# A change to a kernel

A Trainium2 kernel in raw Bass. Each change is traced through the code before it is run; then its result is given, and at the end why.

## The inputs

From the reference program:

~~~python
kernel_name = 'mk_decoder_postln_d1_seqx_r4_33bc7c'
~~~

The reference program's inputs, by name, type and shape:

~~~text
x: float32 [16, 256, 256]
ctx_2048: float32 [16, 77, 512]
L0_attn_Wqkv: float32 [256, 768]
L0_attn_Wproj: float32 [256, 256]
L0_attn_bproj: float32 [256]
L0_xattn_w_qkv: float32 [768, 256]
L0_xattn_w_proj: float32 [256, 256]
L0_xattn_b_proj: float32 [256]
L0_ffn_router_w: float32 [8, 256]
L0_ffn_router_b: float32 [8]
L0_ffn_gate_w: float32 [8, 1024, 256]
L0_ffn_up_w: float32 [8, 1024, 256]
L0_ffn_down_w: float32 [8, 256, 1024]
~~~

## The kernel

This version passes the check below. Parts that the changes do not touch are left out, as marked.

~~~python
import concourse.bass as bass
from concourse import mybir
from contextlib import ExitStack
B, N, C, H, D = 16, 256, 256, 16, 16
NCTX = 77
BAND = 8
P = 128
TT = N // P
KT = C // P
WIN = P + BAND
W0 = [0, N - WIN]
NK = N + NCTX
EPS = 1e-5
SCALE = float(D) ** -0.5
NE, F = 8, 1024
FM = F // P
TM = 384
TMT = TM // P
WDQ = 4
NTILE = (2 * B * N + NE * (TM - 1)) // TM
CAP = B * N + TM
SPARE = NE * CAP
NSLOT = SPARE + TM
LEVELS = (B * N + TM - 1) // TM
NTOK = B * N // P
UNITS, HU = 4, 4
PAIRS = UNITS // 2
MASKED = -1e30
# ... lines 29 to 38 stand in the diff
    def since(self, n):
        return self.low >= n
    def before(self, n):
        return self.high < n
def steps(eng, body, total=B, front=4, back=2, chain=None, per_pair=0, lanes=2):
    for s in range(front):
        body(Step(s, s % lanes, s // lanes, s, s))
    turns = (total - front - back) // lanes
    start = chain.at if chain else 0
    with eng.Fori(0, turns) as i:
        if chain:
            chain.at, chain.inside = i * per_pair + start, 0
        for par in range(lanes):
            body(Step(i * lanes + (front + par), par, i + front // lanes, front + par, total - back - lanes + par))
        if chain:
            assert chain.inside == per_pair, chain.inside
    if chain:
        chain.at, chain.inside = start + turns * per_pair, None
    for s in range(total - back, total):
        body(Step(s, s % lanes, s // lanes, s, s))
def alone(eng):
    eng.nop(nofuse=True)
class Chain:
    def __init__(self, eng, sem):
        self.eng, self.sem, self.at, self.inside = eng, sem, 0, None
    def mark(self, ins):
        self.at = self.at + 1
        if self.inside is not None:
            self.inside += 1
        ins.then_inc(self.sem, 1)
    def wait(self, apart=False):
        self.eng.wait_ge(self.sem, self.at)
        if apart:
            alone(self.eng)
    def link(self, ins, apart=False):
        self.mark(ins)
        self.wait(apart)
def kept_at(b, plane):
    return 2 - plane if b else plane
def project_first(nc, hbm, kept):
# ... lines 79 to 81 left out
    with ctx:
        def sb(name, shape, dt=fp32):
            return ctx.enter_context(nc.sbuf_tensor(name, shape, dt))
        def sem(name):
            return ctx.enter_context(nc.semaphore(name))
# ... lines 87 to 97 left out
        x_loaded = [sem(f"a_x_loaded{i}") for i in range(2)]
# ... lines 99 to 102 left out
        stored = [sem(f"a_stored{i}") for i in range(2)]
        pool_seq = sem("a_pool_seq")
        block = ctx.enter_context(nc.Block())
        @block.sync
        def _(sp):
# ... lines 108 to 125 left out
            def store(st):
                for b, name in ((0, "q1"), (1, "k1")):
                    sp.wait_ge(low_ready, st.s * 3 + (b + 2))
                    alone(sp)
                    sp.dma_start(hbm[name][bass.ds(st.s, 1)].rearrange("a l (m p) t -> p (a l) m t", p=P),
                                 planes[:, st.par, b].rearrange("p l (m t) -> p l m t", m=KT)
                                 ).then_inc(stored[st.par], 16)
                sp.dma_start(hbm["k2"][bass.ds(st.s, 1), :, :, N:].rearrange("a l (m p) t -> p (a l) m t", p=P),
                             cplanes[:, st.par].rearrange("p l (m t) -> p l m t", m=KT)
                             ).then_inc(stored[st.par], 16)
                sp.wait_ge(v_ready, st.s + 1)
                alone(sp)
                sp.dma_start(hbm["v1"][bass.ds(st.s, 1)].rearrange("a (t p) n -> p (a t) n", p=P),
                             vo[:, st.par].rearrange("p t h d -> p t (h d)")).then_inc(stored[st.par], 16)
# ... lines 140 to 146 left out
        def _(pe):
# ... lines 148 to 168 left out
        def _(act):
# ... lines 170 to 198 left out
        def _(dve):
# ... lines 200 to 217 left out
            const = kept["const"]
# ... lines 219 to 224 left out
        def _(pool):
            chain = Chain(pool, pool_seq)
            chain.link(nc.gpsimd.memset(kept["ks"][ROWS:ROWS + 3], 1.0))
            chain.link(nc.gpsimd.memset(kept["va"][:, :, :, :, D:], 1.0))
            chain.link(nc.gpsimd.memset(kept["onesb"][:], 1.0))
            chain.link(nc.gpsimd.memset(kept["eps"][:], EPS))
            chain.link(nc.gpsimd.memset(kept["count"][:], 0.0))
# ... lines 232 to 241 left out
def load_rest(sp, hbm, kept, cross, s, par):
    which = "2" if cross else "1"
    loaded, va = kept["rest_loaded" + which][par], kept["va"]
# ... lines 245 to 251 left out
def attention(nc, hbm, kept, cross):
    fp32, bf16, i32, u32 = mybir.dt.float32, mybir.dt.bfloat16, mybir.dt.int32, mybir.dt.uint32
    ALU, ACT, AX = mybir.AluOpType, mybir.ActivationFunctionType, mybir.AxisListType
    u = "c_" if cross else "b_"
    keys = NK if cross else N
    x_out = hbm["x2" if cross else "x1"]
# ... lines 258 to 262 left out
    with ctx:
        def sb(name, shape, dt=fp32):
            return ctx.enter_context(nc.sbuf_tensor(u + name, shape, dt))
        def sem(name):
            return ctx.enter_context(nc.semaphore(u + name))
        def bank(name):
            return ctx.enter_context(nc.psum_tensor(u + name, [P, 512], fp32))
# ... lines 270 to 280 left out
        on = sb("on", [P, PAIRS, N])
        wp = kept["wp2" if cross else "wp1"]
        bias = kept["bp2" if cross else "bp1"]
        stats = sb("stats", [P, TT, 6])
        mv = sb("mv", [P, 2, TT, 2])
        lnv = sb("lnv", [P, 2, TT])
# ... lines 287 to 293 stand in the diff
        if cross:
            rw, rb, trib, onesb, iota4 = (kept[n] for n in ("rw", "rb", "trib", "onesb", "iota4"))
# ... lines 296 to 298 left out
            idxf = sb("idxf", [P, TT, 2])
            hot = sb("hot", [P, TT * 2, NE])
            hotb = sb("hotb", [P, TT, NE], bf16)
# ... lines 302 to 308 stand in the diff
            slot = sb("slot", [P, 2, TT * 2], u32)
            base = kept["count"]
# ... lines 311 to 319 left out
        m0, m1 = bank("m0"), bank("m1")
# ... lines 321 to 331 left out
        stats_ready, rstd_ready, xn_ready = sem("stats_ready"), sem("rstd_ready"), sem("xn_ready")
        shift_ready = sem("shift_ready")
        tr_filled, tr_drained = sem("tr_filled"), sem("tr_drained")
        dve_seq, act_seq, pool_seq = sem("dve_seq"), sem("act_seq"), sem("pool_seq")
        x_stored = [sem(f"x_stored{i}") for i in range(2)]
        if cross:
# ... lines 338 to 344 stand in the diff
            high_ready, res_ready = sem("high_ready"), sem("res_ready")
            v_drained, planes_ready = sem("v_drained"), sem("planes_ready")
            p_stored = sem("p_stored")
        block = ctx.enter_context(nc.Block())
# ... lines 349 to 357 left out
        def _(sp):
# ... lines 359 to 367 left out
                load_rest(sp, hbm, kept, cross, 1, 1)
# ... lines 369 to 375 stand in the diff
                for b, name in ((0, "q2"), (1, "k2")):
                    sp.dma_start(hbm[name][bass.ds(st.s, 1), :, :, 0:N].rearrange(
# ... lines 378 to 383 left out
            def step(st):
                more, behind = st.before(B - 2), not st.before(B - 2) and not cross
# ... lines 386 to 425 left out
        def _(pe):
# ... lines 427 to 569 left out
            def step(st):
# ... lines 571 to 634 left out
        def _(act):
            chain = Chain(act, act_seq)
            nc.scalar.preload_act_table_set("natural_log_exp_and_others")
            def probabilities(st, pair):
# ... lines 639 to 641 left out
                for e in range(2):
                    h = pair * 2 + e
                    act.wait_ge(st_filled, st.s * H + (h + 1))
                    nc.scalar.activation(pm[:, g % 2, h % HU], st_bank[e][:, 0:wide], ACT.Exp,
                                         scale=SCALE).then_inc(st_drained, 1)
# ... lines 647 to 655 left out
            def drain_x(st):
# ... lines 657 to 659 left out
                nc.scalar.copy(xnT[:].rearrange("p k t -> p (k t)"), m1[:]).then_inc(tr_drained, 1)
            def high_q(st):
# ... lines 662 to 664 left out
                nc.scalar.copy(planes[:, 0, kept_at(0, 0)], m0[:]).then_inc(high_ready, 1)
            def high_k(st):
                act.wait_ge(k_filled, st.s + 1)
                nc.scalar.copy(planes[:, 1, kept_at(1, 0)], m1[:]).then_inc(high_ready, 1)
# ... lines 669 to 674 left out
            def gates(st):
                act.wait_ge(gap_ready, st.s + 1)
                nc.scalar.activation(egap[:], gap[:], ACT.Exp).then_inc(egap_ready, 1)
            def spread(st):
                act.wait_ge(stats_ready, st.s + 1)
                chain.link(nc.scalar.activation(lnv[:, st.par], mv[:, st.par, :, 1], ACT.Ln, bias=eps[:]))
                nc.scalar.activation(rstd[:, st.par], lnv[:, st.par], ACT.Exp, scale=-0.5).then_inc(rstd_ready, 1)
            def norm(st):
                act.wait_ge(shift_ready, st.s + 1)
                if st.since(2):
                    act.wait_ge(x_stored[st.par], st.half * 16)
# ... lines 686 to 692 stand in the diff
            def step(st):
                for pair in range(H // 2):
                    if pair == 6 and not cross and st.before(B - 1):
                        drain_maxima(Step(st.s + 1, 1 - st.par, st.half + st.par, st.low + 1, st.high + 1))
# ... lines 697 to 709 left out
                if cross and st.before(B - 1):
                    drain_maxima(Step(st.s + 1, 1 - st.par, st.half + st.par, st.low + 1, st.high + 1))
# ... lines 712 to 723 left out
        def _(dve):
# ... lines 725 to 756 left out
            def statistics(st):
                dve.wait_ge(op_filled, st.s + 1)
                alone(dve)
                for t in range(TT):
                    last = nc.vector.bn_stats(stats[:, t], m0[:, t * C:(t + 1) * C])
                chain.mark(last)
# ... lines 763 to 767 left out
            def refine(st, n):
                r, t1, mean, var = rstd[:, st.par], newton[:, st.par], mv[:, st.par, :, 0], mv[:, st.par, :, 1]
                if n == 0:
                    dve.wait_ge(rstd_ready, st.s + 1)
                    if st.since(2):
                        dve.wait_ge(xn_ready, st.s - 1)
                    chain.mark(nc.vector.tensor_tensor(t1, r, r, ALU.mult))
                    return
                chain.wait()
                if n == 1:
                    chain.mark(nc.vector.scalar_tensor_tensor(t1, var, EPS, t1, ALU.add, ALU.mult))
                elif n == 2:
                    chain.mark(nc.vector.tensor_scalar(t1, t1, -0.5, 1.5, ALU.mult, ALU.add))
                elif n == 3:
                    chain.mark(nc.vector.tensor_tensor(t1, t1, r, ALU.mult))
                else:
                    nc.vector.scalar_tensor_tensor(shift[:, st.par], mean, -1.0, t1, ALU.mult, ALU.mult
                                                   ).then_inc(shift_ready, 1)
# ... lines 786 to 795 left out
            def choose(st, n):
                if n == 0:
                    dve.wait_ge(lg_filled, st.s + 1)
                    nc.vector.tensor_tensor(logit[:].rearrange("p t e -> p (t e)"), m0[:, 0:TT * NE],
                                            rb[:].rearrange("p t e -> p (t e)"), ALU.add).then_inc(lg_drained, 1)
# ... lines 801 to 806 left out
                elif n == 2:
                    chain.wait(apart=True)
# ... lines 809 to 811 left out
                elif n == 3:
                    chain.wait()
                    nc.vector.tensor_tensor(gap[:], top[:, :, 1], top[:, :, 0], ALU.subtract).then_inc(gap_ready, 1)
# ... lines 815 to 820 left out
                else:
                    chain.wait()
                    hv = hot[:].rearrange("p (t k) e -> p t k e", t=TT)
                    nc.vector.tensor_tensor(hotb[:], hv[:, :, 0], hv[:, :, 1], ALU.add).then_inc(hot_ready, 1)
            def weights(st, n):
                if n == 0:
                    dve.wait_ge(egap_ready, st.s + 1)
# ... lines 828 to 839 stand in the diff
                    if st.since(1):
                        dve.wait_ge(rk_drained, st.s)
                    chain.mark(nc.vector.tensor_tensor(
# ... lines 843 to 857 left out
                elif n == 3:
                    chain.wait()
                    chain.mark(nc.vector.reduce_sum(slotf[:], pick[:], AX.X))
                else:
# ... lines 862 to 868 stand in the diff
                maximum(first, n)
            for n in range(ahead):
                maximum(Step(1, 1, 0, 1, 1), n)
            def step(st):
# ... lines 873 to 923 left out
        def _(pool):
            chain = Chain(pool, pool_seq)
            def split_maxima(st):
# ... lines 927 to 934 left out
                nc.gpsimd.tensor_tensor(nmp[:, st.par, :, 2], nmr[:, st.par], nmp[:, st.par, :, 1],
                                        ALU.subtract).then_inc(nmp_ready, 1)
            def low(st):
                for b in range(2):
# ... lines 939 to 941 left out
                    alone(pool)
                    chain.link(nc.gpsimd.tensor_copy(planes[:, b, kept_at(b, 1)], res[:, b]))
                    nc.gpsimd.tensor_tensor(planes[:, b, kept_at(b, 2)], res[:, b], planes[:, b, kept_at(b, 1)],
# ... lines 945 to 951 stand in the diff
                        pool.indirect_dma_start(
                            out=hbm["xs"], out_offset=bass.IndirectOffsetOnAxis(
                                ap=slot[:, st.par, 2 * t + k:2 * t + k + 1], axis=0),
                            in_=xn[:, st.par, t], in_offset=None).then_inc(scattered[st.par], 16)
            def add_bias(st):
                pool.wait_ge(rest_loaded[st.par], (st.half + 1) * (3 if cross else 2) * 16)
                alone(pool)
                nc.gpsimd.tensor_tensor(resid[:, st.par], resid[:, st.par], bias[:], ALU.add).then_inc(resid_ready, 1)
            split_maxima(Step(0, 0, 0, 0, 0))
            def step(st):
                add_bias(st)
# ... lines 963 to 969 stand in the diff
                for par in range(2):
                    pool.wait_ge(scattered[par], 64 * B // 2)
# ... lines 972 to 978 stand in the diff
        def sb(name, shape, dt=fp32):
            return ctx.enter_context(nc.sbuf_tensor("e_" + name, shape, dt))
        def sem(name):
            return ctx.enter_context(nc.semaphore("e_" + name))
# ... lines 983 to 994 stand in the diff
        h_hi, h_lo = sb("h_hi", [P, FM, TM], fp32r), sb("h_lo", [P, FM, TM], fp32r)
        cross = sb("cross", [P, 2, C])
        y = sb("y", [P, 2, TMT, C])
        over = sb("over", [P, NE, LEVELS])
        tiles = sb("tiles", [P, NE])
# ... lines 1000 to 1011 stand in the diff
        tail_of = sb("tail_of", [1, NE], i32)
# ... lines 1013 to 1015 left out
        y_bank = [bank(f"y{i}") for i in range(2)]
        t_bank = [bank(f"t{i}") for i in range(2)]
        map_ready, first_padded, padded = sem("map_ready"), sem("first_padded"), sem("padded")
        zeros_set, tail_ready = sem("zeros_set"), sem("tail_ready")
        gu_loaded, wd_loaded = kept["gu_loaded"], kept["wd_loaded"]
        xs_loaded = [sem(f"xs_loaded{i}") for i in range(2)]
        gu_high, gu_split = sem("gu_high"), sem("gu_split")
        wd_high, wd_split = sem("wd_high"), sem("wd_split")
        x_filled, x_high, x_split = sem("x_filled"), sem("x_high"), sem("x_split")
# ... lines 1025 to 1032 stand in the diff
            return hbm[name][bass.ds(row, TM)].rearrange("(t p) n -> p t n", p=P)
        def following(st):
            return Step(st.s + 1, 1 - st.par, st.half + st.par, st.low + 1, st.high + 1)
        def y_place(st, t):
            return (t + st.par * TMT) % 2
        @block.sync
        def _(sp):
            sp.wait_ge(zeros_set, 1)
            sp.wait_ge(tail_ready, 1)
            def pad(experts, padded):
# ... lines 1043 to 1057 stand in the diff
                e = sp.value_load(expert_of[0:1, bass.ds(st.s, 1)], min_val=0, max_val=NE - 1)
                if st.since(2):
                    sp.wait_ge(gu_split, st.s * FM - FM)
                for i, name in enumerate(("wg", "wu")):
                    sp.dma_start(gu_raw[:, st.par, i].rearrange("p k n -> p (k n)"), hbm[name][bass.ds(e, 1)].rearrange(
                        "a p n -> p (a n)")).then_inc(gu_loaded[st.par], 16)
                if st.high < 2:
                    sp.dma_start(slots("xs", SPARE), zeros[:]).then_inc(padded, 16)
                    pad(range(2, NE), padded)
# ... lines 1067 to 1072 stand in the diff
                if st.since(1):
# ... lines 1074 to 1086 stand in the diff
                pe.wait_ge(xs_loaded[st.par], st.half * 16 + 16)
                for k in range(KT):
                    for t in range(TMT):
# ... lines 1090 to 1093 left out
            def tile(st):
# ... lines 1095 to 1110 left out
                for t in range(TMT):
                    if st.since(1) or t >= 2:
                        pe.wait_ge(y_ready, st.s * TMT + (t - 1))
# ... lines 1114 to 1127 left out
        def _(act):
# ... lines 1129 to 1150 left out
            def tile(st):
                for m in range(FM):
# ... lines 1153 to 1155 left out
                    nc.scalar.activation(silu[:, m % 2], g_bank[m % 2][:, 0:TM], ACT.Silu).then_inc(silu_ready, 1)
# ... lines 1157 to 1159 left out
                    nc.scalar.copy(h_hi[:, m], h[:, m % 2]).then_inc(h_high, 1)
                if st.before(NTILE - 1):
# ... lines 1162 to 1176 stand in the diff
                    n *= x
                v = const[:, at:at + n]
                return v.rearrange("p (a b) -> p a b", b=shape[-1]) if len(shape) == 2 else v
            chain.link(nc.vector.tensor_tensor(tailf[:], kept["count"][0:1], table(REGION, NE)[0:1], ALU.add))
            nc.vector.tensor_copy(tail_of[:], tailf[:]).then_inc(tail_ready, 1)
            chain.link(nc.vector.tensor_tensor(over[:], count.unsqueeze(2).to_broadcast([P, NE, LEVELS]),
                                               table(LEVEL, NE, LEVELS), ALU.is_gt))
            chain.link(nc.vector.reduce_sum(tiles[:], over[:], AX.X))
            chain.link(nc.vector.tensor_tensor(below[:], tiles[:].unsqueeze(1).to_broadcast([P, NE, NE]),
# ... lines 1186 to 1199 stand in the diff
            nc.vector.tensor_copy(row_of[:], rowf[:]).then_inc(map_ready, 1)
            def gu_part(st, m):
# ... lines 1202 to 1217 left out
            first = Step(0, 0, 0, 0, 0)
            for m in range(FM):
                gu_part(first, m)
# ... lines 1221 to 1234 stand in the diff
                    if st.since(1) or m >= 2:
                        dve.wait_ge(h_split, st.s * FM + (m - 1))
                    nc.vector.tensor_tensor(h[:, m % 2], u_bank[m % 2][:, 0:TM], silu[:, m % 2], ALU.mult
# ... lines 1238 to 1241 left out
                    nc.vector.tensor_tensor(h_lo[:, m], h[:, m % 2], h_hi[:, m], ALU.subtract).then_inc(h_split, 1)
                if st.before(NTILE - 1):
                    x_part(following(st))
# ... lines 1245 to 1258 stand in the diff
        def sb(name, shape, dt=fp32):
# ... lines 1260 to 1398 stand in the diff
        hbm[name] = nc.dram_tensor("scratch_" + name, shape, dt, kind="Internal").ap()
    scratch("q1", [B, 3, C, N], bf16)
    scratch("k1", [B, 3, C, N], bf16)
    scratch("v1", [B, N, H * 2 * D])
    scratch("q2", [B, 3, C, N], bf16)
# ... lines 1404 to 1415 stand in the diff
            gu_loaded=[ctx.enter_context(nc.semaphore(f"gu_loaded{i}")) for i in range(2)],
            wd_loaded=ctx.enter_context(nc.semaphore("wd_loaded")))
        first = ctx.enter_context(ExitStack())
        def keep(name, shape, dt=fp32):
            return first.enter_context(nc.sbuf_tensor(name, shape, dt))
        kept = {
            "qs": keep("qs", [ROWS + 3, 2, H, N], bf16),
            "ks": keep("ks", [ROWS + 3, 2, H, NK], bf16),
            "va": keep("va", [P, 2, TT + 1, H, 2 * D]),
            "resid": keep("resid", [P, 2, TT, C]),
            "wp1": keep("wp1", [P, PAIRS, C]), "wp2": keep("wp2", [P, PAIRS, C]),
# ... lines 1427 to 1435 left out
        for which in "12":
            kept["qk_loaded" + which] = [[ctx.enter_context(nc.semaphore(f"qk{which}_loaded{a}{b}"))
                                          for b in range(HALVES)] for a in range(2)]
            kept["rest_loaded" + which] = [ctx.enter_context(nc.semaphore(f"rest{which}_loaded{a}")) for a in range(2)]
        project_first(nc, hbm, kept)
        attention(nc, hbm, kept, cross=False)
# ... lines 1442 to 1448 stand in the diff
    out = np.zeros((P, NCONST), np.float32)
    out[:, IDENT:IDENT + P] = p == np.arange(P)
    out[:, UPPER:UPPER + P] = p < np.arange(P)
    for t in range(TT):
        apart = np.abs(t * P + p - (W0[t] + np.arange(WIN)))
        out[:, MASK + t * WIN:MASK + (t + 1) * WIN] = np.where(apart <= BAND, 0.0, MASKED)
    out[:, EXPERT:EXPERT + NE] = np.arange(NE)
    out[:, LEVEL:LEVEL + NE * LEVELS] = np.tile(np.arange(LEVELS) * TM, NE)
    out[:, LEVEL] = -1
# ... lines 1458 to 1463 stand in the diff
    import numpy as np
# ... lines 1465 to 1494 left out
    hbm = {n: nc.dram_tensor("in_" + n, a.shape, mybir.dt.from_np(a.dtype), kind="ExternalInput").ap()
           for n, a in arrays.items()}
    hbm["out"] = nc.dram_tensor("out_x", [B, N, C], mybir.dt.float32, kind="ExternalOutput").ap()
# ... lines 1498 to 1500 left out
~~~

## The check

Each version is built for the chip and then run in the instruction-level simulator with its race detector on. The run must end, and the outputs must be finite and agree with the reference within bounds. A version can fail by a data race, a semaphore race, a deadlock, NaN or inf, wrong values, a read of memory that it has not written, or a refusal by the build. The simulator fills memory that was never written with NaN and refuses most reads of bytes that still belong to an earlier tile.

## Change 1, to the kernel above

~~~diff
--- before.py
+++ after.py
@@ -29,10 +29,13 @@
 PLANES = {"q": [(0, 3), (0, 2), (0, 1)], "k": [(0, 3), (1, 3), (2, 3)]}
 ROWS = 6 * D
 AHEAD = 8
-LANES = 4
+GROUP = 4
+ROUNDS = NTOK // GROUP
 HALVES = 2
-SIZES = [P, P, TT * WIN, NE, NE * LEVELS, NE * NE, NTILE * NE, NE]
-IDENT, UPPER, MASK, EXPERT, LEVEL, LOWER, TILE, REGION, NCONST = [sum(SIZES[:i]) for i in range(9)]
+SIZES = [P, P, TT * WIN, NE, NE * LEVELS, NE * NE, NTILE * NE, NE, B * TT, TMT]
+IDENT, UPPER, MASK, EXPERT, LEVEL, LOWER, TILE, REGION, TOKEN, NOWHERE, NCONST = [sum(SIZES[:i]) for i in range(11)]
+CX = C + 4
+AT_TOKEN, AT_EXPERT, AT_GATE, AT_MORE = range(C, CX)
 class Step:
     def __init__(self, s, par, half, low, high):
         self.s, self.par, self.half, self.low, self.high = s, par, half, low, high
@@ -287,7 +290,7 @@
         rstd = sb("rstd", [P, 2, TT])
         newton = sb("newton", [P, 2, TT])
         shift = sb("shift", [P, 2, TT])
-        xn = sb("xn", [P, 2, TT, C])
+        xn = sb("xn", [P, 2, TT, CX if cross else C])
         xnT = sb("xnT", [P, KT, N])
         const, identb, maskb, eps = kept["const"], kept["identb"], kept["maskb"], kept["eps"]
         ident = const[:, IDENT:IDENT + P]
@@ -302,7 +305,7 @@
             gap = sb("gap", [P, TT])
             egap = sb("egap", [P, TT])
             oneg = sb("oneg", [P, TT])
-            gate = sb("gate", [P, 2, TT])
+            gate = sb("gate", [P, TT])
             place = sb("place", [P, TT, NE])
             pick = sb("pick", [P, TT * 2, NE])
             slotf = sb("slotf", [P, TT * 2])
@@ -338,7 +341,7 @@
             lg_filled, lg_drained = sem("lg_filled"), sem("lg_drained")
             hot_ready, rk_filled, rk_drained = sem("hot_ready"), sem("rk_filled"), sem("rk_drained")
             gap_ready, egap_ready = sem("gap_ready"), sem("egap_ready")
-            slot_ready = sem("slot_ready")
+            slot_ready, gates_ready = sem("slot_ready"), sem("gates_ready")
             scattered = [sem(f"scattered{i}") for i in range(2)]
         else:
             q_filled, k_filled, v_filled = sem("q_filled"), sem("k_filled"), sem("v_filled")
@@ -369,7 +372,7 @@
             load_maxima(Step(0, 0, 0, 0, 0))
             def store_x(st):
                 sp.wait_ge(xn_ready, st.s + 1)
-                sp.dma_start(x_out[bass.ds(st.s, 1)].rearrange("a (t p) n -> p (a t) n", p=P), xn[:, st.par]
+                sp.dma_start(x_out[bass.ds(st.s, 1)].rearrange("a (t p) n -> p (a t) n", p=P), xn[:, st.par, :, 0:C]
                              ).then_inc(x_stored[st.par], 16)
             def store_projected(st):
                 sp.wait_ge(planes_ready, st.s * 2 + 2)
@@ -686,7 +689,7 @@
                     if cross:
                         act.wait_ge(scattered[st.par], st.half * 64)
                 for t in range(TT):
-                    last = nc.scalar.activation(xn[:, st.par, t], m0[:, t * C:(t + 1) * C], ACT.Identity,
+                    last = nc.scalar.activation(xn[:, st.par, t, 0:C], m0[:, t * C:(t + 1) * C], ACT.Identity,
                                                 bias=shift[:, st.par, t:t + 1], scale=newton[:, st.par, t:t + 1])
                 last.then_inc(xn_ready, 1)
             drain_maxima(Step(0, 0, 0, 0, 0))
@@ -828,12 +831,12 @@
                     chain.mark(nc.vector.tensor_scalar(oneg[:], egap[:], 1.0, None, ALU.add))
                 elif n == 1:
                     chain.wait()
-                    chain.mark(nc.vector.reciprocal(gate[:, 0], oneg[:]))
+                    chain.mark(nc.vector.reciprocal(gate[:], oneg[:]))
                 else:
                     chain.wait()
-                    chain.link(nc.vector.tensor_tensor(gate[:, 1], egap[:], gate[:, 0], ALU.mult))
-                    nc.vector.tensor_copy(kept["gate"][:, bass.ds(st.s * 2 * TT, 2 * TT)],
-                                          gate[:].rearrange("p k t -> p (k t)"))
+                    chain.link(nc.vector.tensor_tensor(xn[:, st.par, :, AT_GATE], egap[:], gate[:], ALU.mult))
+                    nc.vector.tensor_tensor(xn[:, st.par, :, AT_MORE], gate[:], xn[:, st.par, :, AT_GATE], ALU.subtract)
+                    nc.vector.tensor_copy(xn[:, st.par, :, AT_EXPERT], idxf[:, :, 0]).then_inc(gates_ready, 1)
             def assign(st, n):
                 if n == 0:
                     dve.wait_ge(rk_filled, st.s + 1)
@@ -862,7 +865,6 @@
                     chain.wait()
                     if st.since(2):
                         dve.wait_ge(scattered[st.par], st.half * 64)
-                    nc.vector.tensor_copy(kept["slot"][:, bass.ds(st.s * 2 * TT, 2 * TT)], slotf[:])
                     nc.vector.tensor_copy(slot[:, st.par], slotf[:]).then_inc(slot_ready, 1)
             first = Step(0, 0, 0, 0, 0)
             for n in range(tiles):
@@ -945,7 +947,12 @@
                                             ALU.subtract
                                             ).then_inc(planes_ready, 1)
             def scatter(st):
+                pool.wait_ge(xn_ready, st.s + 1)
+                alone(pool)
+                chain.link(nc.gpsimd.tensor_copy(xn[:, st.par, :, AT_TOKEN].bitcast(u32),
+                                                 const[:, bass.ds(st.s * TT + TOKEN, TT)]))
                 pool.wait_ge(slot_ready, st.s + 1)
+                pool.wait_ge(gates_ready, st.s + 1)
                 alone(pool)
                 for t in range(TT):
                     for k in range(2):
@@ -963,7 +970,7 @@
                 if st.before(B - 1):
                     split_maxima(Step(st.s + 1, 1 - st.par, st.half + st.par, st.low + 1, st.high + 1))
                 tail(scatter if cross else low, st)
-            steps(pool, step, chain=chain, per_pair=6 if cross else 10)
+            steps(pool, step, chain=chain, per_pair=8 if cross else 10)
             last = Step(B - 1, 1, B // 2 - 1, B - 1, B - 1)
             if cross:
                 scatter(last)
@@ -972,7 +979,7 @@
             else:
                 low(last)
 def experts(nc, hbm, kept):
-    fp32, fp32r, i32 = mybir.dt.float32, mybir.dt.float32r, mybir.dt.int32
+    fp32, fp32r, i32, u32 = mybir.dt.float32, mybir.dt.float32r, mybir.dt.int32, mybir.dt.uint32
     ALU, ACT, AX = mybir.AluOpType, mybir.ActivationFunctionType, mybir.AxisListType
     ctx = ExitStack()
     with ctx:
@@ -983,12 +990,14 @@
         def bank(name):
             return ctx.enter_context(nc.psum_tensor("e_" + name, [P, 512], fp32))
         const = kept["const"]
-        zeros = sb("zeros", [P, TMT, C])
+        zeros = sb("zeros", [P, TMT, CX])
         gu_raw, wd_raw = kept["gu_raw"], kept["wd_raw"]
         gu_hi = sb("gu_hi", [P, 2, KT, F], fp32r)
         gu_lo = sb("gu_lo", [P, 2, KT, F], fp32r)
         wd = sb("wd", [P, 2, FM, 2, C], fp32r)
-        xs = sb("xs", [P, 2, TMT, C])
+        xs = sb("xs", [P, 2, TMT, CX])
+        home = sb("home", [P, 2, TMT], u32)
+        gate = sb("gate", [P, 2, TMT])
         x_hi, x_lo = sb("x_hi", [P, KT, TM], fp32r), sb("x_lo", [P, KT, TM], fp32r)
         silu = sb("silu", [P, 2, TM])
         h = sb("h", [P, 2, TM])
@@ -1000,12 +1009,9 @@
         below = sb("below", [P, NE, NE])
         ends = sb("ends", [P, NE])
         skip = sb("skip", [P, NE])
-        n = B * TT * 2
-        behind = sb("behind", [P, n, NE - 1])
-        gaps = sb("gaps", [P, n])
-        past = sb("past", [1, NTILE, NE])
+        past = sb("past", [P, NTILE, NE])
         past2 = sb("past2", [1, NTILE, NE])
-        expf = sb("expf", [1, NTILE])
+        expf = sb("expf", [P, NTILE])
         rowf = sb("rowf", [1, NTILE])
         expert_of = sb("expert_of", [1, NTILE], i32)
         row_of = sb("row_of", [1, NTILE], i32)
@@ -1025,8 +1031,8 @@
         gu_filled, silu_ready = sem("gu_filled"), sem("silu_ready")
         h_ready, h_high, h_split = sem("h_ready"), sem("h_high"), sem("h_split")
         y_filled, cross_ready, y_ready = sem("y_filled"), sem("cross_ready"), sem("y_ready")
-        y_stored = [sem(f"y_stored{i}") for i in range(2)]
-        dve_seq = sem("dve_seq")
+        gate_ready, rows_clear, added = sem("gate_ready"), sem("rows_clear"), sem("added")
+        dve_seq, pool_seq = sem("dve_seq"), sem("pool_seq")
         block = ctx.enter_context(nc.Block())
         DM = FM // WDQ
         def slots(name, row):
@@ -1043,15 +1049,12 @@
                 for e in experts:
                     row = sp.value_load(tail_of[0:1, e:e + 1], min_val=0, max_val=SPARE - TM)
                     sp.dma_start(slots("xs", row), zeros[:]).then_inc(padded, 16)
+            sp.dma_start(hbm["sum"][B * N:].rearrange("(t p) n -> p t n", p=P), zeros[:, :, 0:C]).then_inc(rows_clear, 16)
             pad(range(1), first_padded)
             pad(range(1, 2), padded)
             sp.wait_ge(first_padded, 16)
             sp.dma_start(xs[:, 0], slots("xs", 0)).then_inc(xs_loaded[0], 16)
             sp.wait_ge(map_ready, 1)
-            def store(st):
-                sp.wait_ge(y_ready, st.s * TMT + TMT)
-                alone(sp)
-                sp.dma_start(slots("ys", st.s * TM), y[:, st.par]).then_inc(y_stored[st.par], 16)
             def load(st):
                 if st.high < 1:
                     return
@@ -1067,6 +1070,7 @@
                     sp.wait_ge(padded, NE * 16)
                 if st.since(2):
                     sp.wait_ge(x_filled, st.s - 1)
+                    sp.wait_ge(gate_ready, st.s - 1)
                     alone(sp)
                 row = sp.value_load(row_of[0:1, bass.ds(st.s, 1)], min_val=0, max_val=NSLOT - TM)
                 sp.dma_start(xs[:, st.par], slots("xs", row)).then_inc(xs_loaded[st.par], 16)
@@ -1074,13 +1078,7 @@
                     sp.wait_ge(wd_split, st.s * WDQ)
                 sp.dma_start(wd_raw[:].rearrange("p k n -> p (k n)"), hbm["wd"][bass.ds(e, 1)].rearrange(
                     "a p n -> p (a n)")).then_inc(wd_loaded, 16)
-                if st.since(2):
-                    store(Step(st.s - 2, st.par, st.half - 1, st.low - 2, st.high - 2))
             steps(sp, load, total=NTILE, front=2, back=1)
-            for s in range(NTILE - 2, NTILE):
-                store(Step(s, s % 2, s // 2, s, s))
-            for par in range(2):
-                sp.wait_ge(y_stored[par], ((NTILE + 1 - par) // 2) * 16)
         @block.tensor
         def _(pe):
             def turn(st):
@@ -1162,15 +1160,19 @@
                     x_part(following(st))
                     for q in range(WDQ):
                         wd_part(following(st), q)
+                act.wait_ge(gate_ready, st.s + 1)
                 for t in range(TMT):
                     act.wait_ge(y_filled, st.s * TMT + (t + 1))
-                    nc.scalar.copy(cross[:, y_place(st, t)], y_bank[y_place(st, t)][:, C:]).then_inc(cross_ready, 1)
+                    nc.scalar.activation(cross[:, y_place(st, t)], y_bank[y_place(st, t)][:, C:], ACT.Identity,
+                                         scale=gate[:, st.par, t:t + 1]).then_inc(cross_ready, 1)
             steps(act, tile, total=NTILE, front=2, back=1)
         @block.vector
         def _(dve):
             chain = Chain(dve, dve_seq)
             count = kept["count"][:]
-            nc.vector.memset(zeros[:], 0.0).then_inc(zeros_set, 1)
+            chain.link(nc.vector.memset(zeros[:], 0.0))
+            nc.vector.tensor_copy(zeros[:, :, AT_TOKEN].bitcast(u32), const[:, NOWHERE:NOWHERE + TMT]
+                                  ).then_inc(zeros_set, 1)
             def table(at, *shape):
                 n = 1
                 for x in shape:
@@ -1186,14 +1188,14 @@
                                                table(LOWER, NE, NE), ALU.mult))
             chain.link(nc.vector.reduce_sum(ends[:], below[:], AX.X))
             chain.link(nc.vector.tensor_scalar(skip[:], tiles[:], -float(TM), float(CAP), ALU.mult, ALU.add))
-            chain.link(nc.vector.tensor_tensor(past[:], table(TILE, NTILE, NE)[0:1],
-                                               ends[0:1].unsqueeze(1).to_broadcast([1, NTILE, NE]), ALU.is_ge))
+            chain.link(nc.vector.tensor_tensor(past[:], table(TILE, NTILE, NE),
+                                               ends[:].unsqueeze(1).to_broadcast([P, NTILE, NE]), ALU.is_ge))
             chain.link(nc.vector.reduce_sum(expf[:], past[:], AX.X))
-            chain.link(nc.vector.tensor_tensor(past2[:], past[:],
+            chain.link(nc.vector.tensor_tensor(past2[:], past[0:1],
                                                skip[0:1].unsqueeze(1).to_broadcast([1, NTILE, NE]), ALU.mult))
             chain.link(nc.vector.reduce_sum(rowf[:], past2[:], AX.X))
             chain.link(nc.vector.tensor_scalar(expf[:], expf[:], float(NE - 1), None, ALU.min))
-            chain.link(nc.vector.tensor_copy(expert_of[:], expf[:]))
+            chain.link(nc.vector.tensor_copy(expert_of[:], expf[0:1]))
             chain.link(nc.vector.scalar_tensor_tensor(rowf[:], table(TILE, NTILE, NE)[0:1, :, 0], float(TM), rowf[:],
                                                       ALU.mult, ALU.add))
             chain.link(nc.vector.tensor_scalar(rowf[:], rowf[:], float(SPARE), None, ALU.min))
@@ -1221,14 +1223,6 @@
             x_part(first)
             for q in range(WDQ):
                 wd_part(first, q)
-            region = table(REGION, NE)
-            chain.link(nc.vector.tensor_tensor(
-                behind[:], kept["slot"][:].unsqueeze(2).to_broadcast([P, n, NE - 1]),
-                region[:, 1:].unsqueeze(1).to_broadcast([P, n, NE - 1]), ALU.is_ge))
-            chain.link(nc.vector.tensor_tensor(
-                behind[:], behind[:], skip[:, 0:NE - 1].unsqueeze(1).to_broadcast([P, n, NE - 1]), ALU.mult))
-            chain.link(nc.vector.reduce_sum(gaps[:], behind[:], AX.X))
-            nc.vector.tensor_tensor(kept["slot"][:], kept["slot"][:], gaps[:], ALU.subtract)
             def tile(st):
                 for m in range(FM):
                     dve.wait_ge(silu_ready, st.s * FM + (m + 1))
@@ -1245,14 +1239,51 @@
                     for q in range(WDQ):
                         wd_part(following(st), q)
                 if st.since(2):
-                    dve.wait_ge(y_stored[st.par], st.half * 16)
+                    dve.wait_ge(added, st.s * (TMT * 16) - TMT * 16)
                 for t in range(TMT):
                     dve.wait_ge(cross_ready, st.s * TMT + (t + 1))
-                    nc.vector.tensor_tensor(y[:, st.par, t], y_bank[y_place(st, t)][:, 0:C],
-                                            cross[:, y_place(st, t)], ALU.add).then_inc(y_ready, 1)
+                    nc.vector.scalar_tensor_tensor(y[:, st.par, t], y_bank[y_place(st, t)][:, 0:C],
+                                                   gate[:, st.par, t:t + 1], cross[:, y_place(st, t)],
+                                                   ALU.mult, ALU.add).then_inc(y_ready, 1)
             steps(dve, tile, total=NTILE, front=2, back=1)
-def combine(nc, hbm, kept):
-    fp32, u32 = mybir.dt.float32, mybir.dt.uint32
+        @block.gpsimd
+        def _(pool):
+            chain = Chain(pool, pool_seq)
+            pool.wait_ge(map_ready, 1)
+            def gates(st):
+                pool.wait_ge(xs_loaded[st.par], st.half * 16 + 16)
+                if st.since(2):
+                    pool.wait_ge(y_ready, st.s * TMT - TMT)
+                alone(pool)
+                nc.gpsimd.tensor_copy(home[:, st.par], xs[:, st.par, :, AT_TOKEN].bitcast(u32))
+                for t in range(TMT):
+                    last = nc.gpsimd.tensor_scalar(gate[:, st.par, t:t + 1], xs[:, st.par, t, AT_EXPERT:AT_EXPERT + 1],
+                                                   expf[:, bass.ds(st.s, 1)], xs[:, st.par, t, AT_MORE:AT_MORE + 1],
+                                                   ALU.is_equal, ALU.mult)
+                chain.link(last, apart=True)
+                nc.gpsimd.tensor_tensor(gate[:, st.par], gate[:, st.par], xs[:, st.par, :, AT_GATE], ALU.add
+                                        ).then_inc(gate_ready, 1)
+            def add(st):
+                pool.wait_ge(gate_ready, st.s + 1)
+                if st.since(1):
+                    pool.wait_ge(added, st.s * (TMT * 16))
+                else:
+                    pool.wait_ge(rows_clear, 16)
+                for t in range(TMT):
+                    pool.wait_ge(y_ready, st.s * TMT + (t + 1))
+                    alone(pool)
+                    pool.indirect_dma_start(
+                        out=hbm["sum"], out_offset=bass.IndirectOffsetOnAxis(ap=home[:, st.par, t:t + 1], axis=0),
+                        in_=y[:, st.par, t], in_offset=None, compute_op=ALU.add).then_inc(added, 16)
+            gates(Step(0, 0, 0, 0, 0))
+            def step(st):
+                if st.before(NTILE - 1):
+                    gates(following(st))
+                add(st)
+            steps(pool, step, chain=chain, per_pair=2, total=NTILE, front=2, back=1)
+            pool.wait_ge(added, NTILE * TMT * 16)
+def finish(nc, hbm):
+    fp32 = mybir.dt.float32
     ALU, ACT = mybir.AluOpType, mybir.ActivationFunctionType
     ctx = ExitStack()
     with ctx:
@@ -1260,139 +1291,79 @@
             return ctx.enter_context(nc.sbuf_tensor("o_" + name, shape, dt))
         def sem(name):
             return ctx.enter_context(nc.semaphore("o_" + name))
-        x = sb("x", [P, LANES, TT, C])
-        picked = sb("picked", [P, LANES, TT, 2, C])
-        slot = sb("slot", [P, LANES, TT * 2], u32)
-        gate = sb("gate", [P, LANES, 2, TT])
-        y = sb("y", [P, LANES, TT, C])
-        out = sb("out", [P, LANES, TT, C])
-        stats = sb("stats", [P, TT, 6])
-        mv = sb("mv", [P, LANES, TT, 2])
-        lnv = sb("lnv", [P, LANES, TT])
-        rstd = sb("rstd", [P, LANES, TT])
-        newton = sb("newton", [P, LANES, TT])
-        shift = sb("shift", [P, LANES, TT])
+        x = sb("x", [P, NTOK, C])
+        out = sb("out", [P, NTOK, C])
+        stats = sb("stats", [P, NTOK, 6])
+        mv = sb("mv", [P, NTOK, 2])
+        lnv = sb("lnv", [P, NTOK])
+        rstd = sb("rstd", [P, NTOK])
+        newton = sb("newton", [P, NTOK])
+        shift = sb("shift", [P, NTOK])
         eps = sb("eps", [P, 1])
         eps_set = sem("eps_set")
-        x_loaded = [sem(f"x_loaded{i}") for i in range(LANES)]
-        gathered = [sem(f"gathered{i}") for i in range(LANES)]
-        slot_ready, sum_ready, stats_ready = sem("slot_ready"), sem("sum_ready"), sem("stats_ready")
-        rstd_ready, shift_ready, out_ready = sem("rstd_ready"), sem("shift_ready"), sem("out_ready")
-        stored = [sem(f"stored{i}") for i in range(LANES)]
+        loaded = [sem(f"loaded{i}") for i in range(ROUNDS)]
+        stats_ready, rstd_ready, shift_ready = sem("stats_ready"), sem("rstd_ready"), sem("shift_ready")
+        out_ready, stored = sem("out_ready"), sem("stored")
         dve_seq, act_seq = sem("dve_seq"), sem("act_seq")
         block = ctx.enter_context(nc.Block())
-        def rows(name, st):
-            return hbm[name][bass.ds(st.s, 1)].rearrange("a (t p) n -> p (a t) n", p=P)
-        turns = {"front": LANES, "back": LANES, "lanes": LANES}
-        def earlier(st, n):
-            return Step(st.s - n, (st.par - n) % LANES, st.half - (1 if st.par < n else 0), st.low - n, st.high - n)
+        def part(i):
+            return slice(i * GROUP, (i + 1) * GROUP)
+        def rows(name, i):
+            return hbm[name].rearrange("b (t p) n -> p (b t) n", p=P)[:, part(i)]
         @block.sync
         def _(sp):
-            def step(st):
-                if st.since(LANES):
-                    sp.wait_ge(sum_ready, st.s - (LANES - 1))
-                sp.dma_start(x[:, st.par], rows("x2", st)).then_inc(x_loaded[st.par], 16)
-                if st.since(2):
-                    store(earlier(st, 2))
-            def store(st):
-                sp.wait_ge(out_ready, st.s + 1)
-                sp.dma_start(rows("out", st), out[:, st.par]).then_inc(stored[st.par], 16)
-            steps(sp, step, **turns)
-            for s in range(B - 2, B):
-                store(Step(s, s % LANES, s // LANES, s, s))
-            for par in range(LANES):
-                sp.wait_ge(stored[par], 16 * B // LANES)
-        @block.gpsimd
-        def _(pool):
-            def gather(st):
-                pool.wait_ge(slot_ready, st.s + 1)
-                if st.since(LANES):
-                    pool.wait_ge(sum_ready, st.s - (LANES - 1))
-                alone(pool)
-                for t in range(TT):
-                    for k in range(2):
-                        pool.indirect_dma_start(
-                            out=picked[:, st.par, t, k], out_offset=None, in_=hbm["ys"],
-                            in_offset=bass.IndirectOffsetOnAxis(ap=slot[:, st.par, 2 * t + k:2 * t + k + 1], axis=0),
-                        ).then_inc(gathered[st.par], 16)
-            steps(pool, gather, **turns)
+            for i in range(ROUNDS):
+                sp.dma_start(x[:, part(i)], rows("x2", i)).then_inc(loaded[i], 16)
+            for i in range(ROUNDS):
+                sp.wait_ge(out_ready, i + 1)
+                sp.dma_start(rows("out", i), out[:, part(i)]).then_inc(stored, 16)
+            sp.wait_ge(stored, ROUNDS * 16)
         @block.scalar
         def _(act):
             chain = Chain(act, act_seq)
             nc.scalar.preload_act_table_set("natural_log_exp_and_others")
             act.wait_ge(eps_set, 1)
-            def spread(st):
-                act.wait_ge(stats_ready, st.s + 1)
-                chain.link(nc.scalar.activation(lnv[:, st.par], mv[:, st.par, :, 1], ACT.Ln, bias=eps[:]))
-                nc.scalar.activation(rstd[:, st.par], lnv[:, st.par], ACT.Exp, scale=-0.5).then_inc(rstd_ready, 1)
-            def norm(st):
-                act.wait_ge(shift_ready, st.s + 1)
-                if st.since(LANES):
-                    act.wait_ge(stored[st.par], st.half * 16)
-                for t in range(TT):
-                    last = nc.scalar.activation(out[:, st.par, t], y[:, st.par, t], ACT.Identity,
-                                                bias=shift[:, st.par, t:t + 1], scale=newton[:, st.par, t:t + 1])
+            def spread(i):
+                act.wait_ge(stats_ready, i + 1)
+                chain.link(nc.scalar.activation(lnv[:, part(i)], mv[:, part(i), 1], ACT.Ln, bias=eps[:]))
+                nc.scalar.activation(rstd[:, part(i)], lnv[:, part(i)], ACT.Exp, scale=-0.5).then_inc(rstd_ready, 1)
+            def norm(i):
+                act.wait_ge(shift_ready, i + 1)
+                for t in range(GROUP * i, GROUP * i + GROUP):
+                    last = nc.scalar.activation(out[:, t], x[:, t], ACT.Identity,
+                                                bias=shift[:, t:t + 1], scale=newton[:, t:t + 1])
                 last.then_inc(out_ready, 1)
-            def step(st):
-                spread(st)
-                if st.since(1):
-                    norm(earlier(st, 1))
-            steps(act, step, chain=chain, per_pair=LANES, **turns)
-            norm(Step(B - 1, LANES - 1, B // LANES - 1, B - 1, B - 1))
+            for i in range(ROUNDS):
+                spread(i)
+                if i >= 1:
+                    norm(i - 1)
+            norm(ROUNDS - 1)
         @block.vector
         def _(dve):
             chain = Chain(dve, dve_seq)
             nc.vector.memset(eps[:], EPS).then_inc(eps_set, 1)
-            def address(st):
-                nc.vector.tensor_copy(gate[:, st.par].rearrange("p k t -> p (k t)"),
-                                      kept["gate"][:, bass.ds(st.s * 2 * TT, 2 * TT)])
-                if st.since(LANES):
-                    dve.wait_ge(gathered[st.par], st.half * 64)
-                nc.vector.tensor_copy(slot[:, st.par], kept["slot"][:, bass.ds(st.s * 2 * TT, 2 * TT)]
-                                      ).then_inc(slot_ready, 1)
-            def add(st):
-                dve.wait_ge(x_loaded[st.par], st.half * 16 + 16)
-                dve.wait_ge(gathered[st.par], st.half * 64 + 64)
-                dve.wait_ge(slot_ready, st.s + 1)
-                if st.since(LANES):
-                    dve.wait_ge(out_ready, st.s - (LANES - 1))
-                for t in range(TT):
-                    last = nc.vector.scalar_tensor_tensor(y[:, st.par, t], picked[:, st.par, t, 0],
-                                                          gate[:, st.par, 0, t:t + 1], x[:, st.par, t],
-                                                          ALU.mult, ALU.add)
-                chain.link(last)
-                for t in range(TT):
-                    last = nc.vector.scalar_tensor_tensor(y[:, st.par, t], picked[:, st.par, t, 1],
-                                                          gate[:, st.par, 1, t:t + 1], y[:, st.par, t],
-                                                          ALU.mult, ALU.add)
-                last.then_inc(sum_ready, 1)
-                dve.wait_ge(sum_ready, st.s + 1)
-                for t in range(TT):
-                    last = nc.vector.bn_stats(stats[:, t], y[:, st.par, t])
+            def statistics(i):
+                dve.wait_ge(loaded[i], 16)
+                for t in range(GROUP * i, GROUP * i + GROUP):
+                    last = nc.vector.bn_stats(stats[:, t], x[:, t])
                 chain.link(last, apart=True)
-                for t in range(TT):
-                    last = nc.vector.bn_aggr(mv[:, st.par, t], stats[:, t])
+                for t in range(GROUP * i, GROUP * i + GROUP):
+                    last = nc.vector.bn_aggr(mv[:, t], stats[:, t])
                 last.then_inc(stats_ready, 1)
-            def refine(st):
-                dve.wait_ge(rstd_ready, st.s + 1)
-                r, t1, var = rstd[:, st.par], newton[:, st.par], mv[:, st.par, :, 1]
+            def refine(i):
+                dve.wait_ge(rstd_ready, i + 1)
+                r, t1, mean, var = rstd[:, part(i)], newton[:, part(i)], mv[:, part(i), 0], mv[:, part(i), 1]
                 chain.link(nc.vector.tensor_tensor(t1, r, r, ALU.mult))
                 chain.link(nc.vector.scalar_tensor_tensor(t1, var, EPS, t1, ALU.add, ALU.mult))
                 chain.link(nc.vector.tensor_scalar(t1, t1, -0.5, 1.5, ALU.mult, ALU.add))
                 chain.link(nc.vector.tensor_tensor(t1, t1, r, ALU.mult))
-                nc.vector.scalar_tensor_tensor(shift[:, st.par], mv[:, st.par, :, 0], -1.0, t1, ALU.mult, ALU.mult
+                nc.vector.scalar_tensor_tensor(shift[:, part(i)], mean, -1.0, t1, ALU.mult, ALU.mult
                                                ).then_inc(shift_ready, 1)
-            for s in range(2):
-                address(Step(s, s, 0, s, s))
-            def step(st):
-                if st.before(B - 2):
-                    address(Step(st.s + 2, (st.par + 2) % LANES, st.half + (st.par + 2) // LANES,
-                                 st.low + 2, st.high + 2))
-                add(st)
-                if st.since(1):
-                    refine(earlier(st, 1))
-            steps(dve, step, chain=chain, per_pair=LANES * 6, **turns)
-            refine(Step(B - 1, LANES - 1, B // LANES - 1, B - 1, B - 1))
+            for i in range(ROUNDS):
+                statistics(i)
+                if i >= 1:
+                    refine(i - 1)
+            refine(ROUNDS - 1)
 def program(nc, hbm):
     fp32, bf16 = mybir.dt.float32, mybir.dt.bfloat16
     def scratch(name, shape, dt=fp32):
@@ -1404,12 +1375,12 @@
     scratch("k2", [B, 3, C, NK], bf16)
     scratch("v2", [B, N, H * 2 * D])
     scratch("x1", [B, N, C])
-    scratch("x2", [B, N, C])
-    scratch("xs", [NSLOT, C])
-    scratch("ys", [NTILE * TM, C])
+    scratch("sum", [B * N + TM, C])
+    scratch("xs", [NSLOT, CX])
+    hbm["x2"] = hbm["sum"][0:B * N].rearrange("(b n) c -> b n c", b=B)
     with ExitStack() as ctx:
         routed = {name: ctx.enter_context(nc.sbuf_tensor(name + "s", [P, n], fp32))
-                  for name, n in (("slot", B * TT * 2), ("gate", B * TT * 2), ("count", NE), ("const", NCONST))}
+                  for name, n in (("count", NE), ("const", NCONST))}
         routed.update(
             gu_raw=ctx.enter_context(nc.sbuf_tensor("gu_raw", [P, 2, 2, KT, F], fp32)),
             wd_raw=ctx.enter_context(nc.sbuf_tensor("wd_raw", [P, FM, C], fp32)),
@@ -1442,7 +1413,7 @@
         attention(nc, hbm, kept, cross=True)
         first.close()
         experts(nc, hbm, kept)
-        combine(nc, hbm, kept)
+        finish(nc, hbm)
 def constants():
     import numpy as np
     p = np.arange(P)[:, None]
@@ -1458,6 +1429,8 @@
     out[:, LOWER:LOWER + NE * NE] = (np.arange(NE)[:, None] >= np.arange(NE)).reshape(-1)
     out[:, TILE:TILE + NTILE * NE] = np.repeat(np.arange(NTILE), NE)
     out[:, REGION:REGION + NE] = np.arange(NE) * CAP
+    out[:, TOKEN:TOKEN + B * TT] = p + np.arange(B * TT) * P
+    out[:, NOWHERE:NOWHERE + TMT] = B * N + p + np.arange(TMT) * P
     return out
 def kernel(x, ctx_2048, L0_attn_Wqkv, L0_attn_Wproj, L0_attn_bproj, L0_xattn_w_qkv, L0_xattn_w_proj,
            L0_xattn_b_proj, L0_ffn_router_w, L0_ffn_router_b, L0_ffn_gate_w, L0_ffn_up_w, L0_ffn_down_w):
~~~

### Trace

1. The diff, in order.
- Constants: `LANES` goes. `GROUP`, `ROUNDS`, table fields `TOKEN` and `NOWHERE`, and `CX = 260` arrive.
- Cross attention: `xn` widens to `CX`, `gate` becomes `[P, TT]`, and `gates_ready` is new. The store and norm use columns `0:C`. Gates, expert and token go into `xn` columns 256 to 259. The kept `slot` and `gate` go. Pool `per_pair` goes from 6 to 8.
- Experts: `zeros` and `xs` widen, and `home` and `gate` are new. `past` and `expf` take 128 partitions. The `ys` store and `y_stored` go. Pool gains `gates` and an accumulating scatter `add` into `sum`. ACT and DVE scale by `gate`.
- `combine` becomes `finish`. `x2` becomes a view of `sum`, and `constants()` fills the two new fields.

2. Tables. `SIZES` has 10 entries and 11 names unpack `range(11)`, so `NCONST` is the full sum. `TOKEN` holds p + 128j for 32 values of j. `NOWHERE` holds 4096 + p + 128t for t = 0..2. All are below 2^24, so float to u32 conversion is exact.

3. Could extra columns of `xn[par]` be written while the scatter of step s-2 reads them? ACT `norm(s)` waits `scattered[par] >= half*64`, which is every DMA of that lane up to s-2. Pool's token copy waits `xn_ready >= s+1`, behind that wait. DVE's gates wait `egap_ready`, behind logits made from the normalised `xn`. Both writers are therefore ordered. `store_x` reads only 0:C, so its bytes are disjoint.

4. Does the scatter see all four columns? The token copy is linked. `AT_GATE` is linked, and `AT_MORE` and `AT_EXPERT` follow on the strict FIFO VectorE queue, the last incrementing `gates_ready`. Pool waits `gates_ready` and `slot_ready`. The token link adds one mark per step, two per pair: 6 + 2 = 8, matching `per_pair=8`.

5. Gate arithmetic. Columns hold g2, g1-g2 and the first expert. In experts, `(AT_EXPERT == expf[s]) * AT_MORE + AT_GATE` gives g1 for the first expert and g2 for the second. Pad rows give 0, and their token is a row at or above 4096.

6. `zeros`: memset linked, then the token column copied, then `zeros_set`. SP waits for it before any pad. `padded` receives 1 + 1 + 6 = 8 increments of 16, equal to `NE * 16`. Every row a tile reads has been scattered or padded.

7. `expf` on all partitions: `ends` and `skip` are already `[P, NE]`, and the table is 128 partitions wide. `expert_of` and `past2` take `[0:1]`. `map_ready` is incremented last, after the linked `min`, and Pool waits for it before reading `expf`.

8. Duplicate destinations. The Trainium skill's DMA page says indices within one indirect accumulate must be unique. A tile belongs to one expert, where a token occurs once. Pad rows after a tail are consecutive j with homes 4096 + j, j < 384. All 384 homes in a tile are distinct, so its three concurrent DMAs touch different rows too.

9. Accumulates across tiles. `add(s)` waits `added >= 48s`. For s = 1 that is 48, all of tile 0. For s = 14 it is 672, and for s = 28 it is 1344. No later DMA has been issued, so only the wanted increments can meet the wait. Tile 0 waits `rows_clear`. The end waits 29*48.

10. `y[par]` reuse: DVE waits `added >= 48(s-1)`, which means tiles through s-2. For s = 2 that is 48, tile 0. `gate[par]` reuse: Pool waits `y_ready >= 3(s-1)`, so DVE and, through `cross_ready`, ACT are done with tile s-2. `xs[par]` reload waits `x_filled` and `gate_ready >= s-1`, which covers PE and Pool readers.

11. Is `home[par]` free when `gates(s)` rewrites it? Step 1 issues `gates(2)`, writing `home[:, 0]`, after `add(0)` has issued its DMAs with `ap=home[:, 0, t:t+1]`. At that point Pool has waited `y_ready >= 3` but not `added >= 48`; the latter comes afterwards in `add(1)`. The same holds at s = 14 and s = 28. No wait orders DMA completion with the overwrite. The offset is consumed when Pool generates descriptors: the Trainium skill's DMA page puts SWDGE generation on the Q7 cores, with the SDMA engines only consuming finished descriptors. The index read is then Pool work ahead of the copy in program order. The GPSIMD page warns that program order does not order different Q7 cores, so the hardware margin is thin. A detector that holds the index read open until DMA completion would report it. This place stays open in part.

12. Loop counts. `NTILE` = 11256 // 384 = 29. With front 2 and back 1, there are 13 turns. Each step with `high < 28` links once; the largest `high` in the loop is 27. Two per pair matches. `start` is 3 after `gates(0)` and two front steps.

13. Deadlock: `load(s)` needs `gate_ready >= s-1`, which needs `xs_loaded(s-2)` and `y_ready >= 3(s-3)`. DVE's y for tile s needs `added` through s-2, which needs y of s-2. Every dependency points backwards.

14. Operands. GpSimd touches only SBUF. Both pointer scalars of `tensor_scalar` are fp32 `[P, 1]`. The accumulate is issued from GpSimd, where the DMA page allows it. ACT's PSUM read with a scale pointer is ordinary.

15. `finish`: eight groups of four, each with its own `loaded` semaphore. `(b t)` merges because N = 2P. `newton` is linked before `shift_ready`. `x` and `out` take 32 KiB each after the expert buffers are freed. The kept slot and gate have no printed reader left.

16. Weighing: counts, shapes and arithmetic close. The riskiest new access is the rewrite of `home`. It is closed only by Pool's issue order, `add(s-2)` before `gates(s)`, with index reads in descriptor generation. A pass is the more likely forecast, and a data race there is the main alternative.

Verdict before the run: it passes the check (chance of passing: 60 in 100).

### Result

The version failed with a data race.

~~~text
RaceCondition: Single-core race (core 0)
WRITE(e_home) without proper synchronization with prior op READ(e_home) that updates e_added to 16, but this WRITE only waited on e_added >= 0.
Prior Instruction I-12080 :  PL DMACopy out=[dt.float32@scratch_sum_set:[[256, 4480], [1, 256]]] in=[dt.float32@e_y_set:[[1536, 128], [1, 256]], dt.uint32@e_home_set:[[6, 128], [1, 1]], R[Pool_last_index_12078]] queue=qPoolDynamic mode=Copy oob_is_err=True cce_op=AluOpType.add single_packet=False ant_dge_precooked=False  update:S[e_added]+=16
Current Instruction I-12094 :  PL TensorCopy out=[dt.uint32@e_home_set:[[6, 128], [1, 3]]] in=[dt.uint32@e_xs_set+256:[[1560, 128], [260, 3]]] 
~~~

## Trying a fix

Step 11 found this. The prior instruction is `add(0)`'s DMACopy reading `e_home` and raising `e_added` to 16; the current one is the `home` TensorCopy of `gates(2)`, which waited only for `e_added >= 0`. Pool must await tile s-2's completed DMAs before rewriting its lane.

~~~diff
--- before.py
+++ after.py
@@ -1255,4 +1255,5 @@
                 if st.since(2):
                     pool.wait_ge(y_ready, st.s * TMT - TMT)
+                    pool.wait_ge(added, st.s * (TMT * 16) - TMT * 16)
                 alone(pool)
                 nc.gpsimd.tensor_copy(home[:, st.par], xs[:, st.par, :, AT_TOKEN].bitcast(u32))
~~~

For `gates(2)` the new wait is `added >= 48`, all three DMAs of tile 0; in general it is 48(s-1). `add(s-2)` has issued them already and `add(s-1)` comes later, so neither a deadlock nor an early count arises. No chain mark or space changes. The remaining risk is a fault in later tiles or in `finish` that this race hid. A pass is likely. Chance of passing: 79 in 100.

The patched version passed the check.

The run confirms that `pool.wait_ge(added, st.s * (TMT * 16) - TMT * 16)` cures the race and that no second fault lay behind it in the simulator; the patched version was not run on a chip. Pool issued the three DMAs of `add(s-2)` earlier, and `add(s-1)` asks for the same count. From `s = 2` on, the Pool work in `gates(s)`, and the work that waits for its `gate_ready`, can no longer overlap those DMAs.

## Why change 1 failed

The checker holds a DMA's offset read open until its completion increment, so issue order on Pool does not end that read. The rule comes from the message. Before the change `home` did not exist; the removed `address` had waited `gathered[st.par]` before it rewrote its own offsets.

Harm on a chip is unclear. The DMA page puts descriptor generation on a pair of Q7 cores, and the GPSIMD page lets another core start the next instruction early.

The trace in hindsight. Step 11 found the exact pair and the missing count, then discounted it: "The index read is then Pool work ahead of the copy in program order." It leaned on issue order although it cited the warning that program order does not order different Q7 cores, and left the place "open in part". Step 16 then called the same place "closed only by Pool's issue order", which is no closure.

The printed code showed the pattern. `assign` waits `scattered[st.par]` before it rewrites `slot[:, st.par]`, an offset operand like `home`, although there the rewrite is on VectorE, where Pool's issue order could not have stood in for the wait. The patched version gives `home` the same kind of wait.

The counts of steps 9, 10 and 12 stand on a recount: 29 tiles, 13 turns, 48 per tile.

To carry over. When an indirect DMA takes its offsets from a tile that is rewritten later, check that the rewrite of that tile waits for the DMA's own completion semaphore, as for its data operand. A wait on the data's producer, or one placed after the rewrite, does not order it.
